# A change to a kernel

A Trainium2 kernel in Tile. Each change is traced through the code before it is run; then its result is given, and at the end why.

## The inputs

The reference program's inputs, by name, type and shape:

~~~text
L0_attn_x: float32 [2, 1024, 512]
L0_attn_Wq: float32 [512, 512]
L0_attn_bq: float32 [512]
L0_attn_Bq: float32 [16, 512]
L0_attn_Aq: float32 [512, 16]
L0_attn_Wk: float32 [512, 512]
L0_attn_bk: float32 [512]
L0_attn_Bk: float32 [16, 512]
L0_attn_Ak: float32 [512, 16]
L0_attn_Wv: float32 [512, 512]
L0_attn_bv: float32 [512]
L0_attn_Bv: float32 [16, 512]
L0_attn_Av: float32 [512, 16]
L0_attn_Wo: float32 [512, 512]
L0_attn_bo: float32 [512]
L0_attn_Bo: float32 [16, 512]
L0_attn_Ao: float32 [512, 16]
L0_ffn_Wg: float32 [512, 8]
L0_ffn_W1: float32 [8, 512, 704]
L0_ffn_W3: float32 [8, 512, 704]
L0_ffn_W2: float32 [8, 704, 512]
L0_ffn_sw1: float32 [512, 704]
L0_ffn_sw3: float32 [512, 704]
L0_ffn_sw2: float32 [704, 512]
~~~

## The kernel

This version passes the check below. Parts that the changes do not touch are left out, as marked.

~~~python
from contextlib import ExitStack
from itertools import cycle
import concourse.bass as bass
import concourse.tile as tile
from concourse import mybir
from concourse.masks import make_identity
from concourse._compat import with_exitstack
F32 = mybir.dt.float32
F32R = mybir.dt.float32r
I32 = mybir.dt.int32
AF = mybir.ActivationFunctionType
ALU = mybir.AluOpType
AX = mybir.AxisListType
PSUM = bass.MemoryType.PSUM
# ... lines 15 to 50 stand in the diff
    def f(ap):
        return ap.bitcast(F32)
    const = ctx.enter_context(tc.tile_pool(name="const", bufs=1, side="left"))
    dram = ctx.enter_context(tc.tile_pool(name="dram", bufs=1, space=DRAM))
    x1p0 = ctx.enter_context(tc.tile_pool(name="x1p0", bufs=1, side="left"))
    x1a = x1p0.tile([P, 8, XW], F32, name="x1a")
    x1p1 = ctx.enter_context(tc.tile_pool(name="x1p1", bufs=1, side="right"))
    x1b = x1p1.tile([P, 8, XW], F32, name="x1b")
    ident = const.tile([P, P], F32, name="ident")
    make_identity(nc, ident)
    ones32 = const.tile([P, 32], F32, name="ones32")
    pool.memset(ones32, 1.0)
    bqk_sb = const.tile([P, 8], F32, name="bqk_sb")
    bo_bc = const.tile([P, D], F32, name="bo_bc")
    att_left = ExitStack()
    stk = att_left.enter_context(tc.tile_pool(name="stk", bufs=1, side="left"))
    mp_ = att_left.enter_context(tc.tile_pool(name="mp_", bufs=2, side="left"))
    att_right = ExitStack()
# ... lines 69 to 80 stand in the diff
            for g in range(NG):
                for hl in range(2):
                    qk_d[w, b, g, hl] = dram.tile([P, L], F32, name=f"qkd{w}{b}{g}{hl}")
    v_d = [dram.tile([L, D], F32, name=f"vd{b}") for b in range(B)]
    def load_k(g):
        kt = Ks[g % 2]
        for blk, hl in ((0, 0), (1, 1), (2, 0)):
            sp.dma_start(
# ... lines 89 to 94 stand in the diff
            sp.dma_start(
                out=f(Qs[u % 3][32 * blk : 32 * blk + 32]),
                in_=qk_d[0, g // NG, g % NG, hl].rearrange("(h p) t -> p h t", p=32)[
# ... lines 98 to 134 stand in the diff
        dve.tensor_tensor(ml, mp[0:16, 0:P], f(mh), ALU.subtract)
        for i, m_ in enumerate((mh, ml)):
            sp.dma_start(
                out=f(Qs[u % 3][96 + i : 97 + i, :, :]).rearrange(
                    "o h (q t) -> o (h q) t", t=P
                ),
                in_=f(m_),
            )
# ... lines 143 to 199 stand in the diff
            act.activation(oh, o, AF.Identity, bias=bias)
            dve.scalar_tensor_tensor(ol, o, bias, f(oh), ALU.add, ALU.subtract)
# ... lines 202 to 208 stand in the diff
                for lhs, rhs in ((hi, wh[2]), (lo, wh[2]), (hi, wl[2])):
                    pe.matmul(o, lhs, rhs[:, k, :], start=n == 0, stop=n == 11)
                    n += 1
                    if n % 6 == 0:
                        pre_s1(tb)
            vv = next(vv_s)
            dve.tensor_tensor(vv, o, bv_bc, ALU.add)
            r0 = (tb % 2) * 512 + t4 * P
            sp.dma_start(out=v_d[tb // 2][r0 : r0 + P, :], in_=vv)
        pre = iter(range(2 * LEAD))
# ... lines 219 to 246 stand in the diff
                load_q(1)
                load_k(1)
                load_q(2)
    po, rt, xts = {}, {}, {}
    NB = T // 256
    def p3(nm, side):
# ... lines 253 to 259 stand in the diff
            po['flx'].tile([P, KC, 256], F32R, name=f"xth{nm}", tag="xth", bufs=XTB),
            po['flx'].tile([P, KC, 256], F32R, name=f"xtl{nm}", tag="xtl", bufs=XTB),
        )
    def xpose(xt, half, row, nm):
        tp = bank(f"tp{nm}_{half}", "tp", 2)
        for k in range(KC):
            pe.transpose(tp[:, k * P : k * P + P], row[:, k * P : k * P + P], ident)
        cs = slice(half * P, half * P + P)
        tv = tp.rearrange("p (k t) -> p k t", k=KC)
        act.copy(xt[0][:, :, cs], tv)
        dve.tensor_tensor(xt[1][:, :, cs], tv, f(xt[0][:, :, cs]), ALU.subtract)
    def router_setup():
        fl = po["fl"]
        wgf = fl.tile([P, KC, E], F32, name="wgf")
        sp.dma_start(out=wgf, in_=wg)
        wgr = fl.tile([P, KC, 2, 2 * E], F32R, name="wgr")
        pool.memset(f(wgr), 0.0)
        act.copy(wgr[:, :, 0, 0:E], wgf)
        dve.tensor_tensor(wgr[:, :, 0, E : 2 * E], wgf, f(wgr[:, :, 0, 0:E]), ALU.subtract)
        act.copy(wgr[:, :, 1, 0:E], wgf)
# ... lines 280 to 294 left out
        tokid = fl.tile([P, NT], I32, name="tokid")
        pool.iota(tokid, pattern=[[P, NT]], base=0, channel_multiplier=1)
        for b in range(B):
            pool.tensor_copy(
                x1[b][:, :, D + 1 : D + 2].bitcast(I32),
# ... lines 300 to 303 left out
        for e in range(E):
            pool.memset(erow[:, :, e : e + 1], float(CAP * e))
            pool.memset(efirst[:, :, e : e + 1], float(E - e))
# ... lines 307 to 309 left out
    def logits_a(blk):
        xt = xts[blk]
        lp = bank(f"lg{blk}", "tp", 2)
        n = 0
        for k in range(KC):
            for q in range(2):
                pe.matmul(
                    lp[0 : 2 * E, 0:256], rt["wgr"][:, k, q, :], xt[q][:, k, :],
                    start=n == 0, stop=n == 7,
                )
                n += 1
        lss[blk] = po["fl"].tile([2 * E, 256], F32, name=f"ls{blk}", tag="ls", bufs=2)
        act.copy(lss[blk], lp[0 : 2 * E, 0:256])
    def logits_b(blk):
        lt = bank(f"lt{blk}", "tp", 2)
        for hf in range(2):
            pe.matmul(
                lt[:, hf * E : hf * E + E], lss[blk][:, hf * P : hf * P + P], rt["fold"],
                start=True, stop=True,
            )
        dve.tensor_copy(
            rt["lg"][:, 2 * blk : 2 * blk + 2, :],
            lt[:, 0 : 2 * E].rearrange("p (t e) -> p t e", e=E),
        )
    def prep_block(blk):
        xts[blk] = new_xt(f"s{blk}")
        for hf in range(2):
            i = blk * 2 + hf
            xpose(xts[blk], hf, x1[i // 8][:, i % 8, 0:D], f"s{blk}")
    wchunk, wraw = {}, {}
    def w13_load(e, c):
        w = 512 if c == 5 else 1024
        if e < 0:
            raw = po["frw"].tile([P, 2, 512], F32, name=f"w13r{c}", tag="w13r", bufs=RB)
        else:
            n = (e * 6 + c) % 7
            raw = x1[n // 4][:, n % 4 * 2 : n % 4 * 2 + 2, 0:D]
        raw = raw[:, : w // 512, :]
        src = s13 if e < 0 else w13[e]
        sp.dma_start(
            out=raw, in_=src[:, c * 1024 : c * 1024 + w].rearrange("p (a b) -> p a b", b=512)
        )
        wraw[e, c] = raw
    def w13_split(e, c):
        raw = wraw[e, c]
# ... lines 355 to 361 stand in the diff
        st = small.tile([P, 6], F32, name=f"st{nm}", tag="lnst", bufs=2)
        mv = small.tile([P, 2], F32, name=f"mv{nm}", tag="lnmv", bufs=2)
        sc = small.tile([P, 4], F32, name=f"sc{nm}", tag="lnsc", bufs=2)
        dve.bn_stats(st, src)
# ... lines 366 to 412 stand in the diff
            if kc == 0:
                avs[u] = avp.tile([P, 512], F32, name=f"av{u}", tag="av")
            for h in range(4):
                pe.matmul(
                    avs[u][32 * h : 32 * h + 32, :],
                    vts[g][:, kc, 32 * h : 32 * h + 32],
                    pts[t, h // 2][:, h % 2, :],
                    start=kc == 0,
                    stop=kc == 7,
                    skip_group_check=True,
                )
            for pr in range(2):
# ... lines 425 to 431 stand in the diff
            avt = ap.tile([P, 512], F32, name=f"avt{u}", tag="avt", bufs=2)
            act.copy(avt, avs[u])
            sm = one.tile([P, 512], F32, name=f"sm{u}", tag="one")
            parts = [lambda h, k_=k_: pts[u * 8 + k_, h // 2][:, h % 2, :] for k_ in DIRECT]
            parts.append(lambda h: accs[u, h // 2][:, h % 2, :])
            for i, pf in enumerate(parts):
                for h in range(4):
                    pe.matmul(
                        sm[32 * h : 32 * h + 32, :],
                        ones32,
                        pf(h),
                        start=i == 0,
# ... lines 444 to 449 stand in the diff
            rd = dram.tile([4, 512], F32, name=f"rd{u}")
            sp.dma_start(out=sd, in_=rc[0:P:32, :])
            r16 = ap.tile([P, 16], F32, name=f"r16_{u}", tag="r16", bufs=1)
            sp.dma_start(out=r16, in_=sd.rearrange("h (j c) -> (h j) c", c=16))
            dve.reciprocal(r16, r16)
            sp.dma_start(out=rd.rearrange("h (j c) -> (h j) c", c=16), in_=r16)
            rc = ap.tile([P, 512], F32, name=f"rb{u}", tag="rb", bufs=1)
            for h in range(4):
                sp.dma_start(
                    out=rc[32 * h : 32 * h + 32, :],
# ... lines 460 to 487 stand in the diff
                lo = at_l[:, k, i * P : i * P + P]
# ... lines 489 to 499 stand in the diff
                if u >= 1 and u + 2 < NU:
# ... lines 501 to 548 stand in the diff
    ps = ctx.enter_context(tc.tile_pool(name="ps3", bufs=1, space=PSUM, reuse_waits="tile"))
    po["ps"] = ps
    fl = po["fl"]
    lg, upper, onesq, erow, efirst = (rt[n] for n in ("lg", "upper", "onesq", "erow", "efirst"))
    slot_i = fl.tile([P, NT], I32, name="slot_i")
    xd_d = dram.tile([T, XW], F32, name="xd_d")
    bs_d = dram.tile([T, D], F32, name="bs_d")
    ctx.enter_context(tc.manual_schedule(engines=MAN3))
    def w2_load(e, c):
        if e < 0:
            raw = fr.tile([P, 512], F32, name=f"w2r{c}", tag="bt", bufs=BTB)
        else:
            raw = fr.tile([P, 512], F32, name=f"w2r{e}_{c}", tag="w2r", bufs=4)
        src = s2 if e < 0 else w2[e]
        sp.dma_start(out=raw, in_=src[:, c * 512 : c * 512 + 512])
        wraw[e, 6 + c] = raw
    def w2_split(e, c):
        raw = wraw[e, 6 + c]
        hl = fr.tile([P, 2, 512], F32R, name=f"w2s{e}_{c}", tag="w2s", bufs=6)
        act.copy(hl[:, 0, :], raw)
        pool.tensor_tensor(hl[:, 1, :], raw, f(hl[:, 0, :]), ALU.subtract)
        wchunk[e, 6 + c] = hl
    def ffn1(e, blk, xt, c):
        hp = bank(f"h{e}_{blk}_{c}", "hp", 3)
        wt = wchunk[e, c]
        nw = 1 if c == 5 else 2
        for j in range(nw):
            n = 0
            for k in range(KC):
                ws = [wt[:, q, (k * nw + j) * P : (k * nw + j) * P + P] for q in range(2)]
                for lhs, rhs in ((ws[0], xt[0]), (ws[0], xt[1]), (ws[1], xt[0])):
                    pe.matmul(
                        hp[:, j * 256 : j * 256 + 256], lhs, rhs[:, k, :],
# ... lines 582 to 584 left out
        hs = fr.tile([P, 2, 256], F32R, name=f"hs{e}_{blk}_{c}", tag="hs", bufs=7)
        sl = fr.tile([P, 256], F32, name=f"sl{e}_{blk}_{c}", tag="sl", bufs=2)
        if c < 5:
            act.activation(sl, hp[:, 0:256], AF.Silu)
            dve.tensor_tensor(sl, hp[:, 256:512], sl, ALU.mult)
            act.copy(hs[:, 0, :], sl)
            dve.tensor_tensor(hs[:, 1, :], sl, f(hs[:, 0, :]), ALU.subtract)
        else:
            act.activation(sl[64:128], hp[0:64, 0:256], AF.Silu)
            dve.tensor_tensor(sl[64:128], hp[64:128, 0:256], sl[64:128], ALU.mult)
            act.copy(hs[0:64, 0, :], sl[64:128])
            act.copy(hs[64:128, 1, :], sl[64:128])
            dve.tensor_tensor(
                hs[64:128, 0, :], sl[64:128], f(hs[64:128, 1, :]), ALU.subtract
            )
        return hs
    def ffn2(e, blk, hss, half):
        o = bank(f"y{e}_{blk}_{half}", "y", 2)
        cs = slice(half * P, half * P + P)
        n = 0
        for c in range(6):
            hs, wt = hss[c], wchunk[e, 6 + c]
            if c < 5:
                mm = (
                    (hs[:, 0, cs], wt[:, 0, :]),
                    (hs[:, 1, cs], wt[:, 0, :]),
                    (hs[:, 0, cs], wt[:, 1, :]),
                )
            else:
                mm = ((hs[:, 0, cs], wt[:, 0, :]), (hs[0:64, 0, cs], wt[0:64, 1, :]))
            for lhs, rhs in mm:
                pe.matmul(o, lhs, rhs, start=n == 0, stop=n == 16)
                n += 1
        return o
    def router():
        def t3(nm):
            return fl.tile([P, NT, E], F32, name=nm, tag="r3", bufs=5)
        def t2(nm):
            return fl.tile([P, NT], F32, name=nm)
        def t1(nm):
            return fl.tile([P, E], F32, name=nm)
# ... lines 626 to 628 left out
        mx, sm, gate = t2("mx"), t2("rsum"), t2("gate")
        dve.tensor_reduce(mx, lg, AX.X, ALU.max)
        ex = t3("ex")
        tt(ex, lg, bc(mx), ALU.subtract)
        act.activation(ex, ex, AF.Exp)
        dve.tensor_reduce(sm, ex, AX.X, ALU.add)
        dve.reciprocal(gate, sm)
        oh, fv = t3("oh"), t2("fv")
        tt(oh, lg, bc(mx), ALU.is_equal)
        tt(oh, oh, efirst, ALU.mult)
        dve.tensor_reduce(fv, oh, AX.X, ALU.max)
        tt(oh, efirst, bc(fv), ALU.is_equal)
        def prefix(dst, src, n, w, nm):
            yield
            pi = bank(f"pi{nm}", "tp", 2)
            pe.matmul(pi[:, : n * w], upper, src, start=True, stop=True)
            pt_ = bank(f"pt{nm}", "tp", 2)
            pe.matmul(pt_[:, : n * w], onesq, src, start=True, stop=True)
            a = fl.tile([P, n, w], F32, name=f"sca{nm}")
            c = fl.tile([P, n, w], F32, name=f"scb{nm}")
            dve.tensor_copy(a, pt_[:, : n * w].rearrange("p (t e) -> p t e", e=w))
            sh = 1
            while sh < n:
                dve.tensor_copy(c[:, :sh, :], a[:, :sh, :])
                tt(c[:, sh:, :], a[:, sh:, :], a[:, : n - sh, :], ALU.add)
# ... lines 654 to 657 left out
            tt(dst[:, 1:, :], piv[:, 1:, :], a[:, : n - 1, :], ALU.add)
            return a
        pos = t3("pos")
        tot = yield from prefix(pos, oh.rearrange("p t e -> p (t e)"), NT, E, "o")
        tt(pos, pos, oh, ALU.mult)
        ps1, keep, flat = t2("ps1"), t2("keep"), t2("flat")
        dve.tensor_reduce(ps1, pos, AX.X, ALU.add)
        dve.tensor_scalar(keep, ps1, float(CAP), None, ALU.is_le)
        tt(oh, oh, erow, ALU.mult)
        dve.tensor_reduce(flat, oh, AX.X, ALU.add)
        tt(flat, flat, ps1, ALU.add)
        for b in range(B):
            tt(
                x1[b][:, :, D : D + 1],
                gate[:, b * 8 : b * 8 + 8].rearrange("p (t o) -> p t o", o=1),
                keep[:, b * 8 : b * 8 + 8].rearrange("p (t o) -> p t o", o=1),
                ALU.mult,
            )
        drop, rank = t2("drop"), t2("rank")
        dve.tensor_scalar(drop, keep, -1.0, 1.0, ALU.mult, ALU.add)
        yield from prefix(
# ... lines 679 to 681 left out
        dve.tensor_scalar(filled, tot[:, NT - 1, :], float(CAP), None, ALU.min)
        ca, cb = t1("ca"), t1("cb")
        dve.memset(ca[:, 0:1], 0.0)
        dve.tensor_scalar(ca[:, 1:], filled[:, : E - 1], -1.0, float(CAP), ALU.mult, ALU.add)
        sh = 1
        while sh < E:
            dve.tensor_copy(cb[:, :sh], ca[:, :sh])
            tt(cb[:, sh:], ca[:, sh:], ca[:, : E - sh], ALU.add)
# ... lines 690 to 696 left out
        tt(
            ge, ge,
            filled.rearrange("p (o e) -> p o e", o=1).to_broadcast([P, NT, E]), ALU.mult,
        )
        ds_ = t2("dslot")
        dve.tensor_reduce(ds_, ge, AX.X, ALU.add)
        tt(ds_, ds_, rank, ALU.add)
        tt(flat, flat, ds_, ALU.subtract)
        tt(flat, flat, keep, ALU.mult)
        tt(flat, flat, ds_, ALU.add)
        dve.tensor_scalar(slot_i, flat, -1.0, None, ALU.add)
        for i in range(NT):
            pool.indirect_dma_start(
                out=xd_d,
                out_offset=bass.IndirectOffsetOnAxis(ap=slot_i[:, i : i + 1], axis=0),
# ... lines 712 to 714 left out
    def shared_out(blk, hss):
        for hf in range(2):
            i = blk * 2 + hf
            o = ffn2(-1, blk, hss, hf)
            bt = fr.tile([P, D], F32, name=f"bt{i}", tag="bt", bufs=BTB)
            dve.tensor_tensor(bt, o, x1[i // 8][:, i % 8, 0:D], ALU.add)
            sp.dma_start(out=bs_d[i * P : i * P + P, :], in_=bt)
    xrows, xte = {}, {}
    meta = fl.tile([P, 2 * E, 2], F32, name="meta")
    def load_rows(e):
        for hf in range(2):
            r0 = e * CAP + hf * P
            xd = fr.tile([P, D], F32, name=f"xd{e}{hf}", tag="xd", bufs=4)
            sp.dma_start(out=xd, in_=xd_d[r0 : r0 + P, 0:D])
            xrows[e, hf] = xd
    def prep_expert(e):
        xte[e] = new_xt(f"e{e}")
        for hf in range(2):
            xpose(xte[e], hf, xrows[e, hf], f"e{e}")
    bases = {}
    def load_base(j):
        bases[j] = fr.tile([P, D], F32, name=f"be{j}", tag="bt", bufs=BTB)
        pool.indirect_dma_start(
            out=bases[j],
            out_offset=None,
            in_=bs_d,
            in_offset=bass.IndirectOffsetOnAxis(ap=meta[:, j, 1:2].bitcast(I32), axis=0),
        )
    def expert_out(e, hss):
        for hf in range(2):
            o = ffn2(e, 0, hss, hf)
            j = 2 * e + hf
            bt = bases[j]
            dve.scalar_tensor_tensor(bt, o, meta[:, j, 0:1], bt, ALU.mult, ALU.add)
            layer_norm(bt, bt, fr, f"e{e}{hf}")
            pool.indirect_dma_start(
                out=out,
                out_offset=bass.IndirectOffsetOnAxis(
                    ap=meta[:, j, 1:2].bitcast(I32), axis=0
                ),
                in_=bt,
                in_offset=None,
            )
# ... lines 758 to 773 stand in the diff
        e = -1 if shared else st - NB
        nxt = e + 1 if st >= NB - 1 else None
        xt = xts[st] if shared else xte[e]
        hss = []
        for c in range(6):
            hss.append(ffn1(e, st if shared else 0, xt, c))
            if c == 1 and pend:
                pend()
            for fn, a_ in sched.get((st, c), ()):
                fn(a_)
            n = (st - NB + 1) * 6 + c
            if 0 <= n + AHEAD < E * 6:
                w13_load(*divmod(n + AHEAD, 6))
            if nxt is not None and nxt < E:
                if c == 0 and nxt + 1 < E:
                    load_rows(nxt + 1)
                if c == 3:
                    prep_expert(nxt)
                w13_split(nxt, c)
# ... lines 793 to 799 left out
        if st == NB - 3:
            sp.dma_start(out=meta, in_=xd_d[:, D : D + 2].rearrange("(j p) c -> p j c", p=P))
# ... lines 802 to 804 left out
        if shared:
            pend = lambda st=st, hss=hss: shared_out(st, hss)
        else:
            pend = lambda e=e, hss=hss: expert_out(e, hss)
    pend()
def kernel(**inputs):
    import numpy as np
    import concourse.bacc as bacc
    from concourse.bass_utils import run_bass_kernel_spmd
    g = lambda n: np.asarray(inputs[n])
    a = lambda n: g("L0_attn_" + n)
    m = lambda n: g("L0_ffn_" + n)
    def pack13(w1, w3):
        w1 = w1.reshape(KC, P, H).transpose(1, 0, 2)
        w3 = w3.reshape(KC, P, H).transpose(1, 0, 2)
        cs = []
        for c in range(6):
            s = slice(c * P, min(c * P + P, H))
            cs.append(np.concatenate([w1[:, :, s], w3[:, :, s]], axis=2).reshape(P, -1))
        return np.concatenate(cs, axis=1)
    def pack2(w):
# ... lines 826 to 831 stand in the diff
        "x": x,
# ... lines 833 to 840 stand in the diff
        "s13": pack13(m("sw1"), m("sw3")),
        "s2": pack2(m("sw2")),
    }
    nc = bacc.Bacc("TRN2", target_bir_lowering=False, num_devices=1)
    feeds, args = {}, []
    for n, v in arrays.items():
        v = np.ascontiguousarray(v)
        feeds[f"in_{n}_dram"] = v
        args.append(
            nc.dram_tensor(
                f"in_{n}_dram", v.shape, mybir.dt.from_np(v.dtype), kind="ExternalInput"
            ).ap()
        )
    o = nc.dram_tensor("out_0_dram", (T, D), F32, kind="ExternalOutput").ap()
    with tile.TileContext(nc) as tc:
        kernel_body(tc, *args, o)
    r = run_bass_kernel_spmd(nc, [feeds], core_ids=[0])
    return r.results[0]["out_0_dram"].reshape(B, L, D)
~~~

## The check

Each version is built for the chip and then run in the instruction-level simulator with its race detector on. The run must end, and the outputs must be finite and agree with the reference within bounds. A version can fail by a data race, a semaphore race, a deadlock, NaN or inf, wrong values, a read of memory that it has not written, or a refusal by the build. The simulator fills memory that was never written with NaN and refuses most reads of bytes that still belong to an earlier tile. Tile gives a tile its slot at its first write; tiles of one tag take their slots in the order in which the code first writes them, while other ready work may be reordered; a deadlock over slots is found when the kernel is built. The race detector takes semaphore waits and drains, with what follows from them, as order. Queue order serves between TensorE's matmuls and transposes, except in the row-tile case below; on another engine it does not order a compute instruction's write after an earlier compute instruction's read, whatever the distance. It also counts as data races, when nothing orders them, two engines on one PSUM bank and 32-partition quadrant, reads included; two matmuls from different row tiles of one tiling mode into one bank and quadrant; and two Pool instructions in which different Q7 cores both read or both write the same 16 partitions, the cores being counted from each operand's start partition. A wait on an engine's compute instruction covers its earlier compute instructions. Most reads of SBUF or PSUM bytes last written under another tensor's name are refused, padding included.

## Change 1, to the kernel above

~~~diff
--- before.py
+++ after.py
@@ -15,36 +15,51 @@
 DRAM = bass.MemoryType.DRAM
 P = 128
 B, L, D = 2, 1024, 512
+NU = 16
 T = B * L
 NH, HD = 16, 32
 NG = 4
 KC = D // P
 R = 16
+LR = 64 + R
 LORA = 0.5
 SCALE = HD ** -0.5
 E, CAP, H = 8, 256, 704
 EPS = 1e-5
-RSEED = 0x5F3759DF - 0x400000 + 0x40000000
+RSEED = 0x5F3759DF - (1 << 22) - (1 << 30)
 NT = T // P
-LEAD = 11
+LEAD = 12
 PTB = 11
 MAN1 = {mybir.EngineType.PE}
 MAN3 = {mybir.EngineType.PE}
-DIRECT = (3, 7)
-FIN = 1
-NRM = 7
+DIRECT = (7,)
+FIN = 2
+NRM = 5, 6
 XTB = 5
+ON_DVE = ((1, 0), (1, 1))
+OPROJ_AT = (64, 66, 68, 70, 73, 75, 77, 79)
 RB = 2
 BTB = 4
 AHEAD = 5
 W2_AT = {2: (0, 1), 3: (2,), 4: (3,), 5: (4, 5)}
-MPJ, MPP = 0, 3
+MPJ, MPP = 0, 1
+RDIR = NU - 2
+FINE, NRME = 1, 3
+DVE_END = tuple((i, j) for i in range(1, 7) for j in range(2))
+OPROJ1 = -4
+TAIL = "n s0 s1 s2 p0 o4 o5 s3 p1 o6 s4 o7 a0 s5".split()
+SCHED = {
+    (0, 1): "p2", (0, 2): "a1", (0, 3): "b0", (0, 4): "p3", (0, 5): "b1",
+    (1, 0): "a2 p4", (1, 1): "a3", (1, 2): "b2 a4", (1, 3): "b3 p5", (1, 4): "b4",
+    (1, 5): "a5 p6", (2, 1): "b5 a6", (2, 3): "b6", (2, 5): "p7",
+    (3, 1): "a7", (3, 2): "b7", (3, 3): "r0", (3, 5): "r1", (4, 1): "r2",
+}
 W13 = 5 * 1024 + 512
 W2W = 6 * 512
 XW = D + 2
 @with_exitstack
 def kernel_body(
-    ctx, tc, xT, x, wT, bqk, bvo, lB, lAT, wg, w13, w2, s13, s2, out
+    ctx, tc, xT, x, wT, bqk, bvo, lora, wg, w13, w2, s13, s2, out
 ):
     nc = tc.nc
     pe, act, dve, pool, sp = nc.tensor, nc.scalar, nc.vector, nc.gpsimd, nc.sync
@@ -69,12 +84,12 @@
     wop = att_right.enter_context(tc.tile_pool(name="wop", bufs=1, side="right"))
     one_ps = ExitStack()
     one = one_ps.enter_context(tc.tile_pool(name="one", bufs=3, space=PSUM))
+    avp = one_ps.enter_context(tc.tile_pool(name="avp", bufs=1, space=PSUM))
+    s1p = one_ps.enter_context(tc.tile_pool(name="s1p", bufs=2, space=PSUM))
     wo_h = wop.tile([P, KC, D], F32R, name="wo_h")
     wo_l = wop.tile([P, KC, D], F32R, name="wo_l")
     Ks = [stk.tile([98, 4, 1024], F32R, name=f"ks{i}") for i in range(2)]
     Qs = [stk.tile([98, 4, 512], F32R, name=f"qs{i}") for i in range(3)]
-    for k_ in Ks:
-        pool.memset(f(k_[96:98, :, :]), -1.0)
     qk_d = {}
     for w in range(2):
         for b in range(B):
@@ -89,6 +104,17 @@
                 out=f(kt[32 * blk : 32 * blk + 32]),
                 in_=qk_d[1, g // NG, g % NG, hl].rearrange("(h p) t -> p h t", p=32),
             )
+    def load_v(g):
+        if g < NG:
+            vts[g] = x1b[:, :, g * P : g * P + P]
+        else:
+            vts[g] = mp_.tile([P, 8, P], F32, name=f"vt{g}", tag="vt", bufs=2)
+        sp.dma_start(
+            out=vts[g],
+            in_=v_d[g // NG].rearrange("(c p) d -> p c d", p=P)[
+                :, :, (g % NG) * P : (g % NG) * P + P
+            ],
+        )
     def load_q(u):
         g, qb = u // 2, u % 2
         for blk, hl in ((0, 0), (1, 0), (2, 1)):
@@ -98,37 +124,33 @@
                     :, :, qb * 512 : qb * 512 + 512
                 ],
             )
-    NU = B * NG * 2
     mts, pts, avs, accs, vts = {}, {}, {}, {}, {}
     def s1_step(s, part=None):
         u, j = s // 8, s % 8
         g = u // 2
         if j == 0 and part in (None, 0):
-            mts[u] = mp_.tile([P, 32], F32, name=f"mt{u}", tag="mt", bufs=2)
+            mts[u] = mp_.tile([P, 16], F32, name=f"mt{u}", tag="mt", bufs=2)
         h = j // 2
-        for qt in (2 * (j % 2), 2 * (j % 2) + 1):
+        for half in range(2):
+            if part not in (None, half):
+                continue
+            qt = 2 * (j % 2) + half
+            s1 = s1p.tile([P, 2, 512], F32, name=f"s1_{u}_{h}_{qt}", tag="s1")
             for kh in range(2):
-                if part not in (None, 2 * (qt % 2) + kh):
-                    continue
-                s1 = one.tile([P, 512], F32, name=f"s1_{u}_{h}_{qt}_{kh}", tag="one")
                 pe.matmul(
-                    s1,
+                    s1[:, kh, :],
                     Qs[u % 3][0:96, h, qt * P : qt * P + P],
                     Ks[g % 2][0:96, h, kh * 512 : kh * 512 + 512],
                     start=True,
                     stop=True,
                 )
-                c = (h * 4 + qt) * 2 + kh
-                dve.tensor_reduce(mts[u][:, c : c + 1], s1, AX.X, ALU.max)
+            c = h * 4 + qt
+            dve.tensor_reduce(mts[u][:, c : c + 1], s1, AX.XY, ALU.max)
         if j == MPJ and part in (None, MPP) and u:
             finish_max(u - 1)
     def finish_max(u):
-        m2 = mp_.tile([P, 16], F32, name=f"m2_{u}", tag="m2", bufs=2)
-        dve.tensor_reduce(
-            m2, mts[u].rearrange("p (a b) -> p a b", b=2), AX.X, ALU.max
-        )
         mp = one.tile([P, 512], F32, name=f"mp{u}", tag="one")
-        pe.transpose(mp[0:16, 0:P], m2, ident)
+        pe.transpose(mp[0:16, 0:P], mts[u], ident)
         mh = mp_.tile([16, P], F32R, name=f"mh{u}", tag="mh", bufs=2)
         ml = mp_.tile([16, P], F32R, name=f"ml{u}", tag="ml", bufs=2)
         act.copy(mh, mp[0:16, 0:P])
@@ -143,57 +165,83 @@
     with ExitStack() as ph1, tc.manual_schedule(engines=MAN1):
         wp = ph1.enter_context(tc.tile_pool(name="wp", bufs=1, side="right"))
         sg = ph1.enter_context(tc.tile_pool(name="sg", bufs=2, side="right"))
-        ps = ph1.enter_context(tc.tile_pool(name="ps1", bufs=5, space=PSUM))
+        turn = cycle(range(4))
+        def bank1(nm):
+            if next(turn) == 3:
+                return avp.tile([P, 512], F32, name=nm, tag="av")
+            return one.tile([P, 512], F32, name=nm, tag="one")
         wraw_s = cycle([x1b[:, i, 0:D] for i in range(8)])
+        lraw_s = cycle([x1a[:, i, 0:D] for i in range(4, 8)])
         xraw_s = cycle([x1a[:, i, 0:D] for i in range(4)])
-        vv_s = cycle([x1a[:, i, 0:D] for i in range(4, 8)])
-        lB_sb = wp.tile([R, 4, D], F32, name="lB_sb")
-        lA_sb = wp.tile([R, 4, D], F32, name="lA_sb")
-        sp.dma_start(out=lB_sb, in_=lB)
-        sp.dma_start(out=lA_sb, in_=lAT)
+        vv_s = cycle([x1a[:, i, 0:D] for i in range(4, 6)])
         wh = [wp.tile([P, KC, D], F32R, name=f"wh{i}") for i in range(3)] + [wo_h]
         wl = [wp.tile([P, KC, D], F32R, name=f"wl{i}") for i in range(3)] + [wo_l]
         bv_bc = wp.tile([P, D], F32, name="bv_bc")
-        def load_w(i):
+        def load_w(i, also=lambda k: None):
             raws = []
+            for j in range(2):
+                raw = next(lraw_s)[0:LR]
+                sp.dma_start(out=raw, in_=lora[i, j])
+                raws.append(raw)
             for k in range(KC):
                 raw = next(wraw_s)
                 sp.dma_start(out=raw, in_=wT[i, k])
                 raws.append(raw)
+                also(k)
             return raws
         def prep_w(i, raws):
+            for k, lp in enumerate(fold_w(i, raws)):
+                split_w(i, k, raws, lp)
+        def fold_w(i, raws):
+            ba = []
+            for j, lo in ((0, 64), (1, 32)):
+                t_ = sg.tile([LR, D], F32R, name=f"lora{i}{j}", tag=f"lora{j}", bufs=1)
+                act.copy(t_, raws[j])
+                rows = slice(lo, lo + R)
+                dve.tensor_tensor(t_[rows], raws[j][rows], f(t_[rows]), ALU.subtract)
+                ba.append(t_)
+            lps = []
             for k in range(KC):
-                lp = ps.tile([P, D], F32, name=f"lp{i}{k}", tag="ps")
-                pe.matmul(
-                    lp, lB_sb[:, i, k * P : k * P + P], lA_sb[:, i, :], start=True, stop=True
-                )
-                dve.scalar_tensor_tensor(raws[k], lp, LORA, raws[k], ALU.mult, ALU.add)
-                act.copy(wh[i][:, k, :], raws[k])
-                dve.tensor_tensor(wl[i][:, k, :], raws[k], f(wh[i][:, k, :]), ALU.subtract)
+                if k % 2 == 0:
+                    two = s1p.tile([P, 2, 512], F32, name=f"lp{i}{k}", tag="s1")
+                lp = two[:, k % 2, :]
+                pe.matmul(lp, ba[0][:, k * P : k * P + P], ba[1], start=True, stop=True)
+                lps.append(lp)
+            return lps
+        def split_w(i, k, raws, lp):
+            raw = raws[2 + k]
+            dve.scalar_tensor_tensor(raw, lp, LORA, raw, ALU.mult, ALU.add)
+            act.copy(wh[i][:, k, :], raw)
+            dve.tensor_tensor(wl[i][:, k, :], raw, f(wh[i][:, k, :]), ALU.subtract)
+        def load_xk(tb, k):
+            raw = next(xraw_s)
+            sp.dma_start(out=raw, in_=xT[tb, k])
+            return raw
+        def split_xk(tb, k, raw):
+            hi = sg.tile([P, 512], F32R, name=f"xh{tb}{k}", tag="xh", bufs=6)
+            lo = sg.tile([P, 512], F32R, name=f"xl{tb}{k}", tag="xl", bufs=6)
+            act.copy(hi, raw)
+            (pool if tb == 0 else dve).tensor_tensor(lo, raw, f(hi), ALU.subtract)
+            return hi, lo
         def load_x(tb):
-            res = []
+            return [load_xk(tb, k) for k in range(KC)]
+        def split_x(tb, raws):
+            return [split_xk(tb, k, raw) for k, raw in enumerate(raws)]
+        def proj_k(o, xs, w, g, k):
+            hi, lo = xs[k]
+            a = wh[w][:, k, g * P : g * P + P]
+            c = wl[w][:, k, g * P : g * P + P]
+            for i, (lhs, rhs) in enumerate(((a, hi), (a, lo), (c, hi))):
+                pe.matmul(o, lhs, rhs, start=k + i == 0, stop=k + i == KC + 1)
+        def proj_qk(tb, xs, w, g):
+            o = bank1(f"o{tb}{w}{g}")
             for k in range(KC):
-                raw = next(xraw_s)
-                sp.dma_start(out=raw, in_=xT[tb, k])
-                hi = sg.tile([P, 512], F32R, name=f"xh{tb}{k}", tag="xh", bufs=6)
-                lo = sg.tile([P, 512], F32R, name=f"xl{tb}{k}", tag="xl", bufs=6)
-                act.copy(hi, raw)
-                dve.tensor_tensor(lo, raw, f(hi), ALU.subtract)
-                res.append((hi, lo))
-            return res
-        def proj_qk(tb, xs, w, g):
+                proj_k(o, xs, w, g, k)
+                if k % 2:
+                    pre_s1(tb)
+            store_qk(tb, w, g, o)
+        def store_qk(tb, w, g, o):
             b, c0 = tb // 2, (tb % 2) * 512
-            o = ps.tile([P, 512], F32, name=f"o{tb}{w}{g}", tag="ps")
-            n = 0
-            for k in range(KC):
-                hi, lo = xs[k]
-                a = wh[w][:, k, g * P : g * P + P]
-                c = wl[w][:, k, g * P : g * P + P]
-                for lhs, rhs in ((a, hi), (a, lo), (c, hi)):
-                    pe.matmul(o, lhs, rhs, start=n == 0, stop=n == 11)
-                    n += 1
-                    if n % 6 == 0:
-                        pre_s1(tb)
             bias = bqk_sb[:, w * 4 + g : w * 4 + g + 1]
             oh = sg.tile([P, 512], F32R, name=f"oh{tb}{w}{g}", tag="oh")
             ol = sg.tile([P, 512], F32R, name=f"ol{tb}{w}{g}", tag="ol")
@@ -202,7 +250,7 @@
             sp.dma_start(out=qk_d[w, b, g, 0][:, c0 : c0 + 512], in_=f(oh))
             sp.dma_start(out=qk_d[w, b, g, 1][:, c0 : c0 + 512], in_=f(ol))
         def proj_v(tb, xs, t4):
-            o = ps.tile([P, 512], F32, name=f"v{tb}{t4}", tag="ps")
+            o = bank1(f"v{tb}{t4}")
             n = 0
             for k in range(KC):
                 hi, lo = (z[:, t4 * P : t4 * P + P] for z in xs[k])
@@ -219,28 +267,52 @@
         def pre_s1(tb):
             if tb == 3:
                 for i in pre:
-                    for part in (2 * (i % 2), 2 * (i % 2) + 1):
-                        s1_step(i // 2, part)
+                    s1_step(i // 2, i % 2)
                     break
-        r0 = load_w(0)
+        x0 = []
+        r0 = load_w(0, lambda k: x0.append(load_xk(0, k)))
+        r1 = load_w(1)
         sp.dma_start(out=bqk_sb, in_=bqk)
-        prep_w(0, r0)
-        xs = load_x(0)
-        prep_w(1, load_w(1))
+        lps = fold_w(0, r0)
+        os_ = [bank1(f"o00{g}") for g in range(NG)]
+        xs = []
+        for k in range(KC):
+            split_w(0, k, r0, lps[k])
+            xs.append(split_xk(0, k, x0[k]))
+            for g in range(NG):
+                proj_k(os_[g], xs, 0, g, k)
+            if k == KC - 3:
+                prep_w(1, r1)
+        for k_ in Ks:
+            pool.memset(f(k_[96:98, :, :]), -1.0)
         for tb in range(4):
-            for g in range(NG):
-                for w in range(2):
-                    proj_qk(tb, xs, w, g)
             if tb == 0:
-                sp.dma_start(out=bv_bc, in_=bvo[0:1, :].partition_broadcast(P))
-                sp.dma_start(out=bo_bc, in_=bvo[1:2, :].partition_broadcast(P))
-                prep_w(2, load_w(2))
+                for g in range(NG):
+                    store_qk(0, 0, g, os_[g])
+                    if g == 1:
+                        sp.dma_start(out=bv_bc, in_=bvo[0:1, :].partition_broadcast(P))
+                        r2 = load_w(2)
+                for g in range(NG):
+                    proj_qk(tb, xs, 1, g)
+                    if g == 1:
+                        prep_w(2, r2)
+            else:
+                for g in range(NG):
+                    for w in range(2):
+                        proj_qk(tb, xs, w, g)
+            if tb < 3:
+                xr = load_x(tb + 1)
             for t4 in range(4):
                 proj_v(tb, xs, t4)
+                if t4 == 1 and tb < 3:
+                    xn = split_x(tb + 1, xr)
             if tb == 0:
+                sp.dma_start(out=bo_bc, in_=bvo[1:2, :].partition_broadcast(P))
                 prep_w(3, load_w(3))
-            if tb < 3:
-                xs = load_x(tb + 1)
+            xs = xn
+            if tb == 2:
+                for g in range(NG):
+                    load_v(g)
             if tb == 1:
                 load_k(0)
                 load_q(0)
@@ -253,7 +325,7 @@
         return ctx.enter_context(tc.tile_pool(name=nm, bufs=1, side=side, reuse_waits="tile"))
     def bank(nm, tag, bufs):
         if po["ps"] is one:
-            tag, bufs = "one", 3
+            return one.tile([P, 512], F32, name=nm, tag="one")
         return po["ps"].tile([P, 512], F32, name=nm, tag=tag, bufs=bufs)
     def new_xt(nm):
         return (
@@ -355,7 +427,7 @@
         hl = po["frw"].tile([P, 2, 2, 512], F32R, name=f"w13s{e}_{c}", tag="w13s", bufs=6)
         hi, lo = (hl[:, q, : raw.shape[1], :] for q in range(2))
         act.copy(hi, raw)
-        dve.tensor_tensor(lo, raw, f(hi), ALU.subtract)
+        (pool if e < 0 else dve).tensor_tensor(lo, raw, f(hi), ALU.subtract)
         wchunk[e, c] = hl.rearrange("p q a b -> p q (a b)")
     x1 = (x1a, x1b)
     def layer_norm(dst, src, small, nm):
@@ -366,47 +438,40 @@
         dve.bn_aggr(mv, st)
         hv, rs, q = (sc[:, i : i + 1] for i in range(3))
         dve.tensor_scalar(hv, mv[:, 1:2], -0.5, -0.5 * EPS, ALU.mult, ALU.add)
-        dve.tensor_scalar(q.bitcast(I32), hv.bitcast(I32), 1, None, ALU.logical_shift_right)
         dve.tensor_scalar(
-            rs.bitcast(I32), q.bitcast(I32), -1.0, float(RSEED), ALU.mult, ALU.add
+            rs.bitcast(I32), hv.bitcast(I32), -0.5, float(RSEED), ALU.mult, ALU.add
         )
         for _ in range(3):
             dve.scalar_tensor_tensor(q, rs, hv, rs, ALU.mult, ALU.mult)
             dve.scalar_tensor_tensor(rs, q, 1.5, rs, ALU.add, ALU.mult)
         dve.tensor_scalar(dst, src, mv[:, 0:1], rs, ALU.subtract, ALU.mult)
     ph2 = ExitStack()
-    with ph2, tc.manual_schedule(engines={mybir.EngineType.PE}):
+    with ph2, tc.manual_schedule(engines={mybir.EngineType.PE,mybir.EngineType.DVE,mybir.EngineType.Activation}):
         ptp = att_left.enter_context(
             tc.tile_pool(name="ptp", bufs=PTB, side="left", reuse_waits="tile")
         )
         ap = ph2.enter_context(
             tc.tile_pool(name="ap", bufs=1, side="right", reuse_waits="tile")
         )
-        big = ph2.enter_context(tc.tile_pool(name="big", bufs=2, space=PSUM, reuse_waits="tile"))
-        avp = ph2.enter_context(tc.tile_pool(name="avp", bufs=1, space=PSUM, reuse_waits="tile"))
         at_h = ap.tile([P, NG, L], F32R, name="at_h")
         at_l = ap.tile([P, NG, L], F32R, name="at_l")
-        def st_step(t):
+        def st_step(t, between):
             u, kc = t // 8, t % 8
             g = u // 2
-            for pr in range(2):
-                sb = big.tile([P, 2, 512], F32, name=f"st{t}_{pr}", tag="st")
-                for j in range(2):
-                    h = pr * 2 + j
-                    pe.matmul(
-                        sb[:, j, :],
-                        Ks[g % 2][:, h, kc * P : kc * P + P],
-                        Qs[u % 3][:, h, :],
-                        start=True,
-                        stop=True,
-                    )
-                pt = ptp.tile([P, 2, 512], F32, name=f"pt{t}_{pr}", tag="pt")
-                act.activation(pt, sb, AF.Exp, scale=SCALE)
-                pts[t, pr] = pt
-                if t + LEAD < NS:
-                    s1_step(t + LEAD, pr)
-                elif t + LEAD == NS and pr:
-                    finish_max(NU - 1)
+            for h in range(4):
+                sb = one.tile([P, 512], F32, name=f"st{t}_{h}", tag="one")
+                pe.matmul(
+                    sb,
+                    Ks[g % 2][:, h, kc * P : kc * P + P],
+                    Qs[u % 3][:, h, :],
+                    start=True,
+                    stop=True,
+                )
+                if h % 2 == 0:
+                    pts[t, h // 2] = ptp.tile([P, 2, 512], F32, name=f"pt{t}_{h}", tag="pt")
+                act.activation(pts[t, h // 2][:, h % 2, :], sb, AF.Exp, scale=SCALE)
+                for fn in between[h]:
+                    fn()
         def av_step(t):
             u, kc = t // 8, t % 8
             g = u // 2
@@ -425,7 +490,7 @@
                 if kc == 0:
                     accs[u, pr] = pts[t, pr]
                 elif kc not in DIRECT:
-                    eng = dve if u == NU - 1 else pool
+                    eng = dve if (kc, pr) in (DVE_END if u == NU - 1 else ON_DVE) else pool
                     eng.tensor_tensor(accs[u, pr], accs[u, pr], pts[t, pr], ALU.add)
         fin = {}
         def finish(u):
@@ -444,6 +509,11 @@
                         stop=i == len(parts) - 1,
                         skip_group_check=True,
                     )
+            if u >= RDIR:
+                rc = ap.tile([P, 512], F32, name=f"rc{u}", tag="rc", bufs=1)
+                dve.reciprocal(rc, sm)
+                fin[u] = (avt, rc)
+                return
             rc = ap.tile([P, 512], F32, name=f"rc{u}", tag="rc", bufs=1)
             act.copy(rc, sm)
             sd = dram.tile([4, 512], F32, name=f"sd{u}")
@@ -460,28 +530,25 @@
                     in_=rd[h : h + 1, :].partition_broadcast(32),
                 )
             fin[u] = (avt, rc)
-        def normalize(u):
+        def normalize(u, parts=(0, 1)):
             g, qb = u // 2, u % 2
             avt, rc = fin[u]
-            dve.tensor_tensor(avt, avt, rc, ALU.mult)
             cs = slice(qb * 512, qb * 512 + 512)
-            act.copy(at_h[:, g % NG, cs], avt)
-            dve.tensor_tensor(at_l[:, g % NG, cs], avt, f(at_h[:, g % NG, cs]), ALU.subtract)
-        def load_v(g):
-            vts[g] = ap.tile([P, 8, P], F32, name=f"vt{g}", tag="vt", bufs=2)
-            sp.dma_start(
-                out=vts[g],
-                in_=v_d[g // NG].rearrange("(c p) d -> p c d", p=P)[
-                    :, :, (g % NG) * P : (g % NG) * P + P
-                ],
-            )
+            if 0 in parts:
+                dve.tensor_tensor(avt, avt, rc, ALU.mult)
+                act.copy(at_h[:, g % NG, cs], avt)
+            if 1 in parts:
+                dve.tensor_tensor(at_l[:, g % NG, cs], avt, f(at_h[:, g % NG, cs]), ALU.subtract)
         def load_res(b):
             for i in range(8):
                 r0 = b * L + i * P
                 sp.dma_start(out=x1[b][:, i, 0:D], in_=x[r0 : r0 + P, :])
                 pool.tensor_tensor(x1[b][:, i, 0:D], x1[b][:, i, 0:D], bo_bc, ALU.add)
-        def oproj(b, i):
-            o = one.tile([P, 512], F32, name=f"op{b}{i}", tag="one")
+        def oproj(b, i, per=12):
+            if b:
+                o = s1p.tile([P, 2, 512], F32, name=f"op{b}{i}", tag="s1")[:, 0, :]
+            else:
+                o = one.tile([P, 512], F32, name=f"op{b}{i}", tag="one")
             n = 0
             for k in range(KC):
                 hi = at_h[:, k, i * P : i * P + P]
@@ -489,11 +556,16 @@
                 for lhs, rhs in ((hi, wo_h), (lo, wo_h), (hi, wo_l)):
                     pe.matmul(o, lhs, rhs[:, k, :], start=n == 0, stop=n == 11)
                     n += 1
+                    if n % per == 0 and n < 12:
+                        yield
             row = x1[b][:, i, 0:D]
             dve.tensor_tensor(row, o, row, ALU.add)
             layer_norm(row, row, ap, f"a{b}{i}")
+        def run(gen):
+            for _ in gen:
+                pass
         NS = NU * 8
-        load_v(0)
+        op10 = oproj(1, 0, 3)
         for t in range(NS):
             u, k = t // 8, t % 8
             if k == 0:
@@ -501,48 +573,48 @@
                     load_q(u + 2)
                 if u % 2 == 0 and 2 <= u and u // 2 + 1 < B * NG:
                     load_k(u // 2 + 1)
-                if u % 2 == 0 and u // 2 + 1 < B * NG:
+                if u % 2 == 0 and NG <= u // 2 + 1 < B * NG:
                     load_v(u // 2 + 1)
                 if u % 8 == 5:
                     load_res(u // 8)
-            st_step(t)
+            between = [[], [], [], []]
             if t + LEAD < NS:
-                s1_step(t + LEAD, 2)
+                between[0].append(lambda: s1_step(t + LEAD, 0))
+                between[2].append(lambda: s1_step(t + LEAD, 1))
+            elif t + LEAD == NS:
+                between[0].append(lambda: finish_max(NU - 1))
             if t:
-                av_step(t - 1)
-            if t + LEAD < NS:
-                s1_step(t + LEAD, 3)
-            if k == FIN and u:
+                between[1].append(lambda: av_step(t - 1))
+            st_step(t, between)
+            if k == (FINE if u == NU - 1 else FIN) and u:
                 finish(u - 1)
-            if k == NRM and u:
-                normalize(u - 1)
-            if u in (9, 10) and k < 4:
-                oproj(0, (u - 9) * 4 + k)
+            if u == NU - 1:
+                if k == NRME:
+                    normalize(u - 1)
+            elif u:
+                for p in range(2):
+                    if k == NRM[p]:
+                        normalize(u - 1, (p,))
+            if t in OPROJ_AT:
+                run(oproj(0, OPROJ_AT.index(t)))
+            if t - NS >= OPROJ1:
+                next(op10, None)
         av_step(NS - 1)
-        for i in range(4):
-            oproj(1, i)
         finish(NU - 1)
+        run(op10)
+        for i in range(1, 4):
+            run(oproj(1, i))
         att_left.close()
         po.update(frw=p3("frw", "left"), flx=p3("flx", "left"), fl=p3("fl", "left"), ps=one)
         router_setup()
         for c in range(6):
             w13_load(-1, c)
-        for c in range(2):
-            w13_split(-1, c)
-        for blk in range(4):
-            prep_block(blk)
-            if blk:
-                logits_a(blk - 1)
-                if blk > 1:
-                    logits_b(blk - 2)
-        normalize(NU - 1)
-        for i in range(4, 8):
-            w13_split(-1, i - 2)
-            oproj(1, i)
-            if i == 4:
-                logits_a(3)
-                logits_b(2)
-        logits_b(3)
+        for op in TAIL:
+            if op[0] == "n":
+                normalize(NU - 1)
+            else:
+                {"s": lambda c: w13_split(-1, c), "p": prep_block, "a": logits_a,
+                 "b": logits_b, "o": lambda i: run(oproj(1, i))}[op[0]](int(op[1]))
     att_right.close()
     one_ps.close()
     fr = p3("fr", "right")
@@ -758,16 +830,11 @@
     for c in range(6):
         w2_load(-1, c)
         w2_split(-1, c)
-    sched = {
-        (0, 1): [(prep_block, 4)],
-        (0, 3): [(logits_a, 4)], (0, 4): [(logits_b, 4)],
-        (1, 1): [(prep_block, 5)], (1, 3): [(logits_a, 5)], (1, 4): [(logits_b, 5)],
-        (2, 1): [(prep_block, 6)], (2, 3): [(logits_a, 6)], (2, 4): [(logits_b, 6)],
-        (3, 1): [(prep_block, 7)], (3, 3): [(logits_a, 7)], (3, 4): [(logits_b, 7)],
-    }
+    stage = {"p": prep_block, "a": logits_a, "b": logits_b, "r": lambda _: next(rout, None)}
     rout = router()
-    for key in ((3, 4), (4, 0), (4, 3)):
-        sched.setdefault(key, []).append((lambda _: next(rout, None), 0))
+    sched = {}
+    for at, ops in SCHED.items():
+        sched[at] = [(stage[op[0]], int(op[1])) for op in ops.split()]
     pend = None
     for st in range(NB + E):
         shared = st < NB
@@ -826,6 +893,12 @@
         cs = [w[c * P : c * P + P] for c in range(5)]
         cs.append(np.concatenate([w[640:], w[640:]], axis=0))
         return np.concatenate(cs, axis=1)
+    def rows3(*ms):
+        z = np.zeros((len(ms), LR, D), np.float32)
+        for j, w in enumerate(ms):
+            for r in (0, 32, 64):
+                z[j, r : r + R] = w
+        return z
     x = a("x").reshape(T, D)
     arrays = {
         "xT": x.reshape(4, 512, KC, P).transpose(0, 2, 3, 1),
@@ -833,8 +906,7 @@
         "wT": np.stack([a("W" + n).T.reshape(KC, P, D) for n in "qkvo"]),
         "bqk": np.concatenate([a("b" + n).reshape(4, P).T for n in "qk"], axis=1),
         "bvo": np.stack([a("bv"), a("bo")]),
-        "lB": np.stack([a("B" + n) for n in "qkvo"], axis=1),
-        "lAT": np.stack([a("A" + n).T for n in "qkvo"], axis=1),
+        "lora": np.stack([rows3(a("B" + n), a("A" + n).T) for n in "qkvo"]),
         "wg": m("Wg").reshape(KC, P, E).transpose(1, 0, 2),
         "w13": np.stack([pack13(m("W1")[e], m("W3")[e]) for e in range(E)]),
         "w2": np.stack([pack2(m("W2")[e]) for e in range(E)]),
~~~

### Trace

1. Hunks in order.
   - Constants: LEAD 12, DIRECT (7,), FIN 2, NRM (5, 6), RSEED, TAIL and SCHED tables.
   - PSUM pools: `avp` (bufs=1) and `s1p` (bufs=2, two banks each) open beside `one` (bufs=3). `big` and `ps1` go.
   - `load_v` moves. Groups 0 to 3 land in `x1b`, later ones in `mp_` tag vt.
   - `s1_step` uses [P, 2, 512] tiles in tag s1. `mt` shrinks to 16 columns and `m2` goes.
   - Phase 1: LoRA in three row bands of 80 rows. `bank1` rotates one/av, `os_` holds four accumulators, and x loads are split.
   - `w13_split` uses Pool for e < 0. `layer_norm` gets a new seed.
   - Phase 2: `manual_schedule` now names PE, DVE and Activation. `st_step` runs callbacks from `between`.
   - `finish`, `normalize` and `oproj` are split up, and the tail follows a list.
   - Host: `lora` array by `rows3`.

2. PSUM space: `one` 3 banks, `avp` 1, `s1p` 2 × 2 = 4, so 8 of 8. Phase 1 opens no other PSUM pool. It fits exactly.

3. SBUF in phase 2, bytes per partition.
   - Left: const 2720, x1a 16448, Ks and Qs 32768 + 24576, mp_ 128 + 2048 + 8192, ptp 11 × 4096 = 45056. Sum 131936.
   - Right: x1b 16448, wo 16384, at_h and at_l 32768, avt/rc/r16/rb 8256, layer-norm scraps about 200. Sum about 74050.
   - Total about 206000 against about 212800.
   - Phase 1: left 86880; right 32832 + wp 51200 + sg (24576 + 8192 + 4096). Total 207776, which leaves about 5000. Both fit.

4. LoRA bands. B uses lo=64, giving rows hi, hi, lo. A uses lo=32, giving hi, lo, hi. One matmul with K=80 gives hi·hi + hi·lo + lo·hi. Rows between bands are zeros from `rows3`, and `act.copy(t_, raws[j])` writes all 80 rows before the matmul. The values are sound.

5. Seed. `hv` is negative, so its int32 reading is b − 2^31, where b is the pattern of v/2. Times −0.5 gives −b/2 + 2^30. Adding RSEED leaves 0x5F3759DF − 2^22 − b/2, and b = bits(v) − 2^23 makes this 0x5F3759DF − bits(v)/2. It equals the old seed up to rounding.

6. Phase 1 slots. Does `prep_w(1, r1)` at k=1 jam tag s1, with lp00 and lp02 holding both slots? lp12 needs the slot of lp02, whose readers `split_w(0, 2..3)` come later in the code. Those readers are DVE work, and MAN1 holds only PE, so DVE may run them ahead. They depend only on matmuls already issued and on the raws. No cycle. The four `os_` banks are one, one, one, av, and the next `bank1` calls follow `store_qk`. `pre` has 24 entries, and the calls in tb 3 number 8 × 2 + 4 × 2 = 24, so LEAD 12 is fully primed.

7. V in `x1b`. v_d[0] is stored in tb 0 and 1, and `load_v(0..3)` comes after tb 2. `load_res(1)` overwrites x1b at u=13, while groups 0 to 3 are last read for u=7. Same name, and tracked by Tile.

8. The phase 2 line is now `tc.manual_schedule(engines={mybir.EngineType.PE,mybir.EngineType.DVE,mybir.EngineType.Activation})`. ACT and DVE thus issue in the order of the code, as PE already did. Question: does any tile's first write stand, in code, before the last access of the tile whose slot it needs? With all three engines in code order that can close a cycle.

9. Tag one, 3 slots: each st tile is read by its exp straight after its matmul; mp is read inside `finish_max`, sm inside `finish`, op inside `oproj`. Each last access precedes later first writes. Tag s1: each reduce follows its matmuls, and op10 uses s1 only from t=124, when the s1 steps have ended (t + 12 ≥ 128 from t=116). Both close.

10. Tag pt, 11 slots, at t = 8(u+1)+2: accs[u] 2, kc 7 of u 2, kc 0 to 2 of u+1 6. That is 10, and `finish(u)` then frees four. It closes by one slot.

11. Tag av, 1 slot. `avs[u] = avp.tile([P, 512], F32, name=f"av{u}", tag="av")` at kc 0 takes the slot at its first matmul. That is `av_step(8u)`, called by `between[1].append(lambda: av_step(t - 1))` at t = 8u+1, between h=1 and h=2 of `st_step`. The last read of avs[u−1] is `act.copy(avt, avs[u])` in `finish(u - 1)`, called when k == FIN = 2, at t = 8u+2 after the whole `st_step`. The release thus stands after the first write in code.

12. By hand.
   - u=0: `av_step(0)` at t=1 takes the slot, free after phase 1's last av user, which was evacuated in tb 3.
   - u=1: at t=9 the PE order is st9_0, s1 (s=21, half 0), st9_1, first matmul of av1, s1 half 1 after st9_2, st9_3.
   - The matmul of av1 needs av0 released, which needs ACT's copy of avs[0] in `finish(0)`.
   - ACT order from t=9 is exp 9_0, 9_1, 9_2, 9_3, then exp 10_0 to 10_3, then that copy at t=10.
   - Exp 9_2 needs the matmul st9_2, which sits behind the av1 matmul on PE.
   - So PE's av1 waits for ACT's copy, the copy waits in order behind exp 9_2, and exp 9_2 waits for PE behind av1.

13. Could the earlier kernel have met the same shape? There FIN was 1 and `finish` also came after `av_step(t - 1)` at k=1, with avp bufs=1. Only PE was manual, so ACT could take the copy of av0 before exps not yet ready: the copy depends only on `av_step(7)`, issued at t=8. The new engine set removes that freedom. No other slot exists, since `avp` is opened with bufs=1.

14. Remaining places.
   - op10 takes four steps from t=124 to 127; its k=3 part needs normalize(14), called at t=123.
   - `oproj(0, 4..7)` from t=73 follows normalize(7) at t=69 and 70.
   - at_h for b=1 is overwritten from t=77 in columns 0 to 511, already consumed by t=70.
   - These orders hold but come after t=9.

15. Weighing: arithmetic, space and read orders hold. The cycle of step 12 depends on no timing, since PE and ACT are pinned to code order and the tag has one slot. It is met at u=1, and deadlocks over slots are found when the kernel is built. The forecast is a deadlock on av1.

Verdict before the run: it deadlocks (chance of passing: 4 in 100).

### Result

The version deadlocked.

~~~text
DeadlockException: Deadlock detected!
Tile vt6_4179 (needed by I-4180, InstDMACopy from kernel.py::112) is waiting for a slot of tag 'vt' of pool 'mp_' (bufs=2); all of that tag's slots are held by vt4_2901, vt5_3428.
Tile av1_1608 (needed by I-1609, InstMatmult from kernel.py::481) is waiting for a slot of tag 'av' of pool 'avp' (bufs=1); all of that tag's slots are held by av0_1375.
If the tiles on a line above must be live at the same time, raise bufs= for their tag or give some of them another tag.
  line 927, in kernel: with tile.TileContext(nc) as tc:
~~~

## Trying a fix

Step 12 found it: av1 waits for avp's only slot, held by av0; vt6 waits behind it for vt4 or vt5. The repair must let ACT's copy of av0 pass later exps. Narrowing the engine set does so, without moving finish or needing a ninth PSUM bank.

~~~diff
--- before.py
+++ after.py
@@ -447,5 +447,5 @@
         dve.tensor_scalar(dst, src, mv[:, 0:1], rs, ALU.subtract, ALU.mult)
     ph2 = ExitStack()
-    with ph2, tc.manual_schedule(engines={mybir.EngineType.PE,mybir.EngineType.DVE,mybir.EngineType.Activation}):
+    with ph2, tc.manual_schedule(engines={mybir.EngineType.PE}):
         ptp = att_left.enter_context(
             tc.tile_pool(name="ptp", bufs=PTB, side="left", reuse_waits="tile")
~~~

With only PE in code order, the ACT copy of avs[u-1] depends on matmuls up to av_step(8u-1), all issued before the first write of the next av tile, so it can free the slot. PSUM stays at 8 banks and SBUF is unchanged. vt6 needs only the av steps that read vt4. The remaining risk is a slot wait in tag pt, close to its 11 slots, or a fault in the tail or in the SCHED order that the deadlock hid. Chance of passing: 90 in 100.

The patched version passed the check.

The run confirms that holding only PE to code order ends the slot deadlock; the patched version was not run on a chip. The patch cures the fault for the check and gives up the code order of ACT and DVE that the change had added. By the code, `finish(u - 1)` at k=0 for every u, the last one with its `FINE` included, would also release the `av` slot before its next first write. No run tested that. So "must let ACT's copy of av0 pass later exps" was too strict: letting the copy pass them is one repair, and placing it earlier in the code is another.

## Why change 1 failed

The rule that decides the case is that a wait for a slot closes a circle when no other slot of the tag can come free and the instruction that would free it stands, on a listed engine, behind work that needs the waiting one. It follows from the code and the message together. Before the change only TensorE was listed, so ScalarE could take the copy out of `av` early, because the copy depends only on matmuls issued before the next `av` tile.

On a chip. The build stops while the instructions are being ordered, so no program exists and nothing reaches a chip.

The trace in hindsight. The forecast of a deadlock on `av1` was right. Steps 8, 11 and 12 decided it. Step 13 named the freedom that the new engine set removes, and the patched version confirms that this freedom breaks the circle.

Step 1 says that `finish` is split up. The diff only gives it a branch for `u >= RDIR`. Step 11 gives k == 2 for every u, but the last u uses `FINE` = 1, so `finish(14)` stands at t=121. That is still after `av_step(120)`, and the finding does not change.

Step 10 counts one slot too many, without effect on the verdict. `av_step(t - 1)` runs from `between[1]`, so the last accesses of the two kc 1 tiles stand in code before the first write of the second kc 2 tile at h=2. The peak in code order is nine tiles (accs[u] 2, kc 7 of u 2, kc 0 and 1 of u+1 4, the first of kc 2), so tag pt closes by two slots, not by one.

The `vt6` line was not foreseen. It follows from the same circle, since the `vt` tiles are read by `av_step` matmuls that queue behind the stuck one.

To carry over. When an engine is added to a manual schedule, check for every tag with few slots that the last access of the old tile stands in code before the first write of the new one, or that no listed engine's queue closes a circle between them.
